# A change to a kernel

A Trainium2 kernel in raw Bass. Each change is traced through the code before it is run; then its result is given, and at the end why.

## The inputs

From the reference program:

~~~python
kernel_name = 'mk_cond_resid_d4_seqx_r8_14c954'
~~~

The reference program's inputs, by name, type and shape:

~~~text
x: float32 [32, 32, 512]
itok_Bx16_0_63: int32 [32, 16]
itok_B_207_1644: int32 [32]
itok_B_2_6: int32 [32]
itok_B_0_23: int32 [32]
itok_B_0_7: int32 [32]
L0_cond_Wq: float32 [4096, 512]
L0_cond_Wk: float32 [1024, 512]
L0_cond_Wv: float32 [1024, 512]
L0_cond_Wo: float32 [512, 4096]
L0_cond_q_norm_w: float32 [128]
L0_cond_k_norm_w: float32 [128]
L0_cond_k_cache: float32 [64, 32, 8, 128]
L0_cond_v_cache: float32 [64, 32, 8, 128]
L1_cond_W_gate: float32 [1376, 512]
L1_cond_W_up: float32 [1376, 512]
L1_cond_W_down: float32 [512, 1376]
L1_cond_A_gate: float32 [1, 16, 16, 512]
L1_cond_B_gate: float32 [1, 16, 1376, 16]
L1_cond_A_up: float32 [1, 16, 16, 512]
L1_cond_B_up: float32 [1, 16, 1376, 16]
L1_cond_A_down: float32 [1, 16, 16, 1376]
L1_cond_B_down: float32 [1, 16, 512, 16]
L2_cond_W: float32 [512, 512]
L2_cond_b: float32 [512]
L2_cond_lora_As: float32 [32, 512, 16]
L2_cond_lora_Bs: float32 [32, 16, 512]
L3_cond_W: float32 [512, 512]
L3_cond_Wr: float32 [8, 512]
L3_cond_A: float32 [8, 16, 512]
L3_cond_B: float32 [8, 512, 16]
~~~

## The kernel

This version passes the check below. Parts that the changes do not touch are left out, as marked.

~~~python
from contextlib import ExitStack
import numpy as np
import concourse.bass as bass
from concourse import mybir
from concourse.alu_op_type import AluOpType as ALU
ACT = mybir.ActivationFunctionType
AX = mybir.AxisListType
F32 = mybir.dt.float32
I32 = mybir.dt.int32
P = 128
B, S, HID = 32, 32, 512
TOK = B * S
TILES = TOK // P
SEQ_PER_TILE = P // S
KT = HID // P
D = 128
HQ, HK = 32, 8
REP = HQ // HK
HALVES = 2
HKH = HK // HALVES
HQH = HQ // HALVES
PAGES, PSIZE, NPP = 64, 32, 16
L = PSIZE * NPP
CHUNKS = L // P
KEYS = L + P
STEPS = HALVES * TILES
PAIRS = SEQ_PER_TILE * HKH
BLOCKS = REP * HKH // 4 + 2
# ... lines 29 to 32 left out
F = 1376
FT = -(-F // P)
FLAST = F - (FT - 1) * P
RANK = 16
SEQ_PER_GROUP = P // RANK
GROUPS = B // SEQ_PER_GROUP
GTOK = TOK // GROUPS
E3 = 8
AR = E3 * RANK + E3
NTOK = 512
# ... lines 43 to 65 left out
        np.arange(0, D, 2, dtype=np.float32) / np.float32(D))).astype(np.float32)
# ... lines 67 to 90 left out
def build(nc, t):
    with ExitStack() as whole:
        def sem(name):
            return whole.enter_context(nc.semaphore(name))
        def sb(scope, name, shape, dt=F32):
            return scope.enter_context(nc.sbuf_tensor(name, shape, dt))
        def ps(scope, name, shape, dt=F32):
            return scope.enter_context(nc.psum_tensor(name, shape, dt))
# ... lines 99 to 104 stand in the diff
        wo = sb(att, "wo", [P, HQH, HID])
        xt = sb(att, "xt", [P, KT, P])
        qT = sb(att, "qT", [P, 2, HKH, SEQ_PER_TILE, P])
        kTn = sb(att, "kTn", [P, 2, HKH, P])
        vN = sb(att, "vN", [P, 2, HKH, D])
        kc = sb(att, "kc", [P, 2, NPP, HKH * PSIZE])
        vc = sb(att, "vc", [P, 2, CHUNKS, HKH * D])
        probs = sb(att, "probs", [P, 2, KEYS])
        pT = sb(att, "pT", [P, 2, KEYS])
        oT = sb(att, "oT", [P, HQH, P])
# ... lines 115 to 120 stand in the diff
        sink = sb(att, "sink", [P, TILES, D])
        sq = sb(att, "sq", [P, 512])
        tq = sb(att, "tq", [P, 512])
# ... lines 124 to 137 stand in the diff
        mm = ps(att, "mm", [P, MM_BANKS, 512])
        seqtok_i = sq[:, 0:TILES].bitcast(I32)
        pos = sq[:, TILES:2 * TILES]
# ... lines 141 to 172 stand in the diff
            return pool_[:, a:a + n]
        w2 = carve(KT * HID).rearrange("p (k h) -> p k h", k=KT)
        a2 = carve(B * KT * RANK).rearrange("p (g k c) -> p g k c", g=GROUPS, k=KT)
        b2 = carve(GROUPS * HID).rearrange("p (g h) -> p g h", g=GROUPS)
        bias2 = carve(KT)
        w3 = carve(KT * HID).rearrange("p (k h) -> p k h", k=KT)
        ar3 = carve(KT * AR).rearrange("p (k c) -> p k c", k=KT)
        b3 = carve(HID)
        lang_i = carve(TILES).bitcast(I32)
        assert off[0] <= 2 * GROUPS * F
        off[0] = 0
        pool_ = act_t[:].rearrange("p f t -> p (f t)")
        lang = carve(TILES)
        route = [carve(TILES * E3).rearrange("p (t e) -> p t e", t=TILES) for _ in range(8)]
        route1 = [carve(TILES) for _ in range(8)]
        hg = carve(TILES * P).rearrange("p (t c) -> p t c", t=TILES)
        hgT = carve(TILES * P).rearrange("p (t c) -> p t c", t=TILES)
        xnat = carve(TILES * HID).rearrange("p (t h) -> p t h", t=TILES)
        res = carve(TILES * HID).rearrange("p (t h) -> p t h", t=TILES)
        const_in = sem("const_in")
        setup_in = sem("setup_in")
        table_in = sem("table_in")
        xt_in = sem("xt_in")
# ... lines 196 to 202 stand in the diff
        block_done = sem("block_done")
        squared = sem("squared")
        summed = sem("summed")
        var_made = sem("var_made")
# ... lines 207 to 210 left out
        roped = sem("roped")
        turned = sem("turned")
# ... lines 213 to 215 left out
        scored = sem("scored")
# ... lines 217 to 224 left out
        pool_went_on = sem("pool_went_on")
        pt_read = sem("pt_read")
        pv_done = sem("pv_done")
# ... lines 228 to 231 left out
        ad_in = sem("ad_in")
        bd_in = sem("bd_in")
        a2_in = sem("a2_in")
        agu_spread = sem("agu_spread")
        ad_spread = sem("ad_spread")
        a2_spread = sem("a2_spread")
        bgu_in = sem("bgu_in")
        agu_in = sem("agu_in")
        wd_in = sem("wd_in")
        wf_in = [sem(f"wf_in{j}") for j in range(2)]
        bf_in = [sem(f"bf_in{j}") for j in range(2)]
        l23_in = sem("l23_in")
        ids_in = sem("ids_in")
        y_turned = sem("y_turned")
        xa_made = sem("xa_made")
        low_done = sem("low_done")
        low_made = sem("low_made")
        gu_done = sem("gu_done")
# ... lines 250 to 268 left out
        def spread_group(raw, group, g, n):
            return (group.rearrange("p k (b r) -> p k b r", b=SEQ_PER_GROUP),
                    raw[:, SEQ_PER_GROUP * g:SEQ_PER_GROUP * (g + 1)].rearrange("p b (k r) -> p k b r", k=n))
        block = whole.enter_context(nc.Block())
        @block.sync
        def _(sp):
            def load_w(n, half):
                sp.dma_start(wqkv[:, n], t["wqkv"][half, n]).then_inc(w_in[n], 16)
            def load_wo(half):
                sp.dma_start(wo[:], t["wo"][half]).then_inc(wo_in, 16)
# ... lines 279 to 295 stand in the diff
            sp.dma_start(ident[:], t["const"][:, C_IDENT:C_IDENT + P]).then_inc(const_in, 16)
            sp.dma_start(keyno[:], t["const"][:, C_KEY:C_KEY + L]).then_inc(const_in, 16)
            sp.dma_start(other[:].rearrange("p a b -> p (a b)"),
                         t["const"][:, C_OTHER:C_OTHER + SEQ_PER_TILE * P]).then_inc(const_in, 16)
            for n in range(1, BLOCKS):
                load_w(n, 0)
# ... lines 302 to 307 stand in the diff
            gather(1, 0, 1)
            with sp.Fori(1, 14) as pair:
                for j in range(2):
                    gather_when_free(2 * pair + j, 0, j)
            for n in range(BLOCKS):
                if n == 4:
                    gather_when_free(28, 0, 0)
                sp.wait_ge(block_done, BLOCKS * (TILES - 1) + n + 1)
                load_w(n, 1)
            for b in range(29, B):
                gather_when_free(b, 0, b % 2)
            for b in range(2):
# ... lines 320 to 401 stand in the diff
            sp.wait_ge(out_sent, 16 * TILES)
        L23_ALL = 16 * (6 + B)
        @block.tensor
        def _(pe):
            def project(n, part, tile, half1):
                b, before = bank_use("block", n, tile=tile)
# ... lines 408 to 415 left out
                if part == 1:
                    last.then_inc(block_done, 1)
            def turn(m, tile):
                b, before = bank_use("turn", m, tile=tile)
                pe.wait_ge(roped, 5 * tile + m + 1)
# ... lines 421 to 423 left out
                last.then_inc(turned, 1)
            def scores(s, k, par):
                b, g = k // HKH, k % HKH
                pe.wait_ge(masked, PAIRS * s + k)
# ... lines 428 to 434 stand in the diff
            def turn_probs(s, k):
                pe.wait_ge(normed, PAIRS * s + k + 1)
                pe.wait_ge(pt_read, PAIRS * s + k)
                for c in range(KEYS // P):
                    last = nc.tensor.transpose(pt_ps[:, c * P:(c + 1) * P], probs[:, k % 2, c * P:(c + 1) * P], ident[:])
                last.then_inc(probs_turned, 1)
            def values(s, k, par):
# ... lines 442 to 447 stand in the diff
                if k == 0:
                    pe.wait_ge(v_read, s + 1)
                nc.tensor.matmul(o_ps[:, 0:P], vN[:, par, g, :], pT[:, k % 2, L:KEYS],
                                 start=False, stop=True).then_inc(pv_done, 1)
# ... lines 452 to 479 left out
            pe.sem_inc(probs_turned, 2)
# ... lines 481 to 495 left out
            pe.wait_ge(y_added, STEPS)
            for tile in range(TILES):
                for k in range(KT):
                    last = nc.tensor.transpose(bank[:, tile, k * P:(k + 1) * P], y[:, tile, k * P:(k + 1) * P], ident[:])
                last.then_inc(y_turned, 1)
            pe.wait_ge(agu_spread, 2 * GROUPS)
            pe.wait_ge(xa_made, TILES)
            for w in range(2):
                for g in range(GROUPS):
                    o = bank[:, 2 * w + g // 2, GTOK * (g % 2):GTOK * (g % 2) + GTOK]
                    for k in range(KT):
                        last = nc.tensor.matmul(o, a_gu[:, w, g, k, :],
# ... lines 508 to 535 stand in the diff
                for f in range(FT):
                    m = P if f < FT - 1 else FLAST
                    last = nc.tensor.matmul(bank[:, g // 2, GTOK * (g % 2):GTOK * (g % 2) + GTOK],
                                            a_d[0:m, g, f, :],
                                            act_t[0:m, f, GTOK * g:GTOK * (g + 1)], start=(f == 0), stop=(f == FT - 1))
                if g % 2 == 1:
                    last.then_inc(low_done, 1)
            pe.wait_ge(wd_in, 16)
            pe.wait_ge(bd_in, 16 * B)
# ... lines 545 to 559 left out
            pe.wait_ge(l23_in, L23_ALL)
            pe.wait_ge(a2_spread, GROUPS)
# ... lines 562 to 612 left out
        def _(act):
            def square(n, tile):
                b, _ = bank_use("block", n, tile=tile)
                act.wait_ge(block_done, BLOCKS * tile + n + 1)
# ... lines 617 to 619 left out
            def read_v(tile, par):
                b, _ = bank_use("block", 5, tile=tile)
                act.wait_ge(block_done, BLOCKS * tile + 6)
# ... lines 623 to 625 left out
                act.sem_inc(bank_free[b], 1)
            def read_turned(m, tile, par):
                b, _ = bank_use("turn", m, tile=tile)
                act.wait_ge(turned, 5 * tile + m + 1)
# ... lines 630 to 633 left out
                else:
                    nc.scalar.copy(kTn[:, par].rearrange("p h t -> p (h t)"), mm[:, b]).then_inc(turn_read, 1)
                act.wait_ge(turn_read, 5 * tile + m + 1)
                act.sem_inc(bank_free[b], 1)
            def exps(s, k):
                act.wait_ge(masked, PAIRS * s + k + 1)
                nc.scalar.activation(probs[:, k % 2], probs[:, k % 2], ACT.Exp, bias=minv[:, k % 2:k % 2 + 1],
                                     scale=-1.0, accum_out=psum_[:, k % 2:k % 2 + 1]).then_inc(exped, 1)
            def read_o(s, k):
                b, g = k // HKH, k % HKH
                act.wait_ge(pv_done, PAIRS * s + k + 1)
# ... lines 645 to 648 left out
            def read_pt(s, k):
                act.wait_ge(probs_turned, 2 + PAIRS * s + k + 1)
                nc.scalar.copy(pT[:, k % 2], pt_ps[:, 0:KEYS]).then_inc(pt_read, 1)
            def load_xt(tile):
                act.wait_ge(block_done, BLOCKS * tile)
# ... lines 654 to 676 left out
                    if k == 12 and load:
                        load_xt(s + 2)
            act.sem_inc(o_free, 1)
            act.sem_inc(oT_free, 1)
# ... lines 681 to 686 stand in the diff
            nc.scalar.activation(sin_t, red[:], ACT.Sin).then_inc(setup_a, 1)
            act.wait_ge(setup_v, 18)
            nc.scalar.activation(cos_t, trig[:], ACT.Sin).then_inc(setup_a, 1)
            act.wait_ge(tables_made, 1)
# ... lines 691 to 699 left out
            exps(0, 1)
            read_pt(0, 0)
            with act.Fori(0, STEPS // 2 - 1) as i:
                step(2 * i, 0)
# ... lines 704 to 712 stand in the diff
                               bank[:, tile].rearrange("p (k t) -> p k t", k=KT)).then_inc(xa_made, 1)
            def silu(f, j, m):
                for n in range(2):
                    act.wait_ge(gu_done, 4 * f + 2 * n + 1)
                    i = 2 * f + n
                    if not isinstance(f, int) or i >= 2:
                        act.wait_ge(act_made, i - 1)
                    nc.scalar.activation(gated[0:m, n, :], bank[0:m, 4 * j + n, :], ACT.Silu).then_inc(silu_done, 1)
# ... lines 721 to 726 left out
            for tile in range(TILES):
                act.wait_ge(x_turned, tile + 1)
                nc.scalar.copy(xnat[:, tile, :], bank[:, 3 + tile % 2, :]).then_inc(xnat_made, 1)
            act.wait_ge(rv, 12)
            nc.scalar.activation(route1[3], route1[2], ACT.Exp).then_inc(ratio_done, 1)
            for h in range(2):
                act.wait_ge(hg_turned, h + 1)
                nc.scalar.copy(hgT[:, 4 * h:4 * h + 4, :], bank[:, 3 + h].rearrange("p (t c) -> p t c", t=4)).then_inc(hgt_made, 1)
        @block.vector
        def _(dve):
            def norm_rows(n, tile):
                b, _ = bank_use("block", n, tile=tile)
                i = 5 * tile + n
                dve.wait_ge(squared, i + 1)
                nc.vector.tensor_reduce(ss, sq[:].rearrange("p (h d) -> p h d", h=4), AX.X, ALU.add).then_inc(summed, 1)
                dve.wait_ge(summed, i + 1)
                nc.vector.tensor_scalar(var, ss, 1.0 / D, ATT_EPS, ALU.mult, ALU.add).then_inc(var_made, 1)
            def scale_rows(n, tile):
                b, _ = bank_use("block", n, tile=tile)
# ... lines 746 to 749 left out
                nc.vector.tensor_tensor(tq[:].rearrange("p (h d) -> p h d", h=4),
                                        mm[:, b].rearrange("p (h d) -> p h d", h=4),
                                        rstd.unsqueeze(2).to_broadcast([P, 4, D]), ALU.mult).then_inc(scaled, 1)
                dve.wait_ge(scaled, i + 1)
                dve.sem_inc(bank_free[b], 1)
            def rope_cos(n, tile):
                i = 5 * tile + n
                dve.wait_ge(roped, i)
                tab = (cosq if n < 4 else cosk)[:, bass.ds(tile % TILES, 1), :].to_broadcast([P, 4, D])
                nc.vector.tensor_tensor(rc[:].rearrange("p (h d) -> p h d", h=4),
                                        tq[:].rearrange("p (h d) -> p h d", h=4), tab, ALU.mult).then_inc(cos_done, 1)
            def make_mask(tile, b):
                i = SEQ_PER_TILE * tile + b
                col = seqlen[:, bass.ds((SEQ_PER_TILE * tile + b) % B, 1)]
                nc.vector.tensor_scalar(mask[:, b % 2, 0:L], keyno[:], col, NEG, ALU.is_ge, ALU.mult).then_inc(mask_made, 1)
                nc.vector.tensor_copy(mask[:, b % 2, L:KEYS], other[:, b, :]).then_inc(mask_made, 1)
            def mask_scores(s, k):
                b = k // HKH
                dve.wait_ge(scored, PAIRS * s + k + 1)
                if k % HKH == 0:
                    dve.wait_ge(mask_made, 2 * (SEQ_PER_TILE * s + b + 1))
                dve.wait_ge(probs_turned, PAIRS * s + k + 1)
                dve.sem_inc(vector_went_on, 1)
                nc.vector.tensor_tensor_reduce(out=probs[:, k % 2], in0=sc[:, 0:KEYS], in1=mask[:, b % 2],
                                               scale=-SCALE, scalar=BIG, op0=ALU.add, op1=ALU.min,
                                               accum_out=minv[:, k % 2:k % 2 + 1]).then_inc(masked, 1)
            def norm_probs(s, k):
                dve.wait_ge(exped, PAIRS * s + k + 1)
                nc.vector.reciprocal(rinv[:, k % 2:k % 2 + 1], psum_[:, k % 2:k % 2 + 1]).then_inc(inverted, 1)
                dve.wait_ge(inverted, PAIRS * s + k + 1)
                nc.vector.tensor_scalar(probs[:, k % 2], probs[:, k % 2], rinv[:, k % 2:k % 2 + 1], None,
                                        ALU.mult).then_inc(normed, 1)
            def add_y(s, last):
                b, _ = bank_use("out", 0, step=s, last=last)
                dve.wait_ge(out_done, s + 1)
                dve.sem_inc(oT_free, 1)
                yt = y[:, bass.ds(s % TILES, 1), :].rearrange("p o h -> p (o h)")
                nc.vector.tensor_tensor(yt, mm[:, b], yt, ALU.add).then_inc(y_added, 1)
                dve.wait_ge(y_added, s + 1)
                dve.sem_inc(bank_free[b], 1)
            def step(s, par, last=False, first=False):
                for k in range(PAIRS):
# ... lines 792 to 806 left out
                    if (k + 2) % HKH == 0:
                        b = (k + 2) // HKH + 1
                        if b < SEQ_PER_TILE:
                            dve.wait_ge(masked, PAIRS * s + k + 2)
                            make_mask(s, b)
                        elif not last:
                            dve.wait_ge(masked, PAIRS * s + k + 2)
                            make_mask(s + 1, b - SEQ_PER_TILE)
                add_y(s, last)
            n_setup = [0]
            def chain(ins):
# ... lines 818 to 824 stand in the diff
            halfd = D // 2
            a3, t3 = (x[:].rearrange("p (t f) -> p t f", t=TILES) for x in (ang, turns))
            chain(nc.vector.tensor_tensor(a3, pos.unsqueeze(2).to_broadcast([P, TILES, halfd]),
                                          freq.unsqueeze(1).to_broadcast([P, TILES, halfd]), ALU.mult))
            def reduce_angle(dst, quarter):
                chain(nc.vector.tensor_scalar(turns[:], ang[:], 1.0 / (2.0 * PI), quarter, ALU.mult, ALU.add))
                chain(nc.vector.tensor_scalar(turns[:], turns[:], ROUND, -ROUND, ALU.add, ALU.add))
                src = ang
                for part in (TWO_PI_1, TWO_PI_2, TWO_PI_3):
                    chain(nc.vector.scalar_tensor_tensor(out=dst[:], in0=turns[:], scalar=-part, in1=src[:],
# ... lines 835 to 843 left out
            for ctab, stab, w in ((cosq, sinq, wq_row), (cosk, sink, wk_row)):
                lo = w[:, 0:halfd].unsqueeze(1).to_broadcast([P, TILES, halfd])
                hi = w[:, halfd:D].unsqueeze(1).to_broadcast([P, TILES, halfd])
                chain(nc.vector.tensor_tensor(ctab[:, :, 0:halfd], c3, lo, ALU.mult))
                chain(nc.vector.tensor_tensor(ctab[:, :, halfd:D], c3, hi, ALU.mult))
                chain(nc.vector.scalar_tensor_tensor(out=stab[:, :, 0:halfd], in0=s3, scalar=-1.0, in1=hi,
# ... lines 850 to 855 stand in the diff
            make_mask(0, 0)
            make_mask(0, 1)
            for n in range(5):
                norm_rows(n, 0)
# ... lines 860 to 862 left out
            norm_probs(0, 0)
            mask_scores(0, 1)
            with dve.Fori(0, STEPS // 2 - 1) as i:
                step(2 * i, 0)
# ... lines 867 to 875 stand in the diff
                                      bank[:, tile].rearrange("p (k t) -> p k t", k=KT)).then_inc(xa_made, 1)
            own2 = own[:].unsqueeze(1).to_broadcast([P, 2, GTOK])
            def keep_own(i, src, dst, scale, done, made):
                dve.wait_ge(done, i)
                nc.vector.scalar_tensor_tensor(out=dst.rearrange("p (g t) -> p g t", g=2),
                                               in0=src.rearrange("p (g t) -> p g t", g=2), scalar=scale, in1=own2,
                                               op0=ALU.mult, op1=ALU.mult).then_inc(made, 1)
# ... lines 883 to 886 left out
            def gate_times_up(f, j, m):
                for n in range(2):
                    dve.wait_ge(gu_done, 4 * f + 2 * n + 2)
                    dve.wait_ge(silu_done, 2 * f + n + 1)
                    nc.vector.tensor_tensor(act_t[0:m, bass.ds(f, 1), NTOK * n:NTOK * (n + 1)].rearrange("p o t -> p (o t)"),
                                            gated[0:m, n, :], bank[0:m, 4 * j + 2 + n, :], ALU.mult).then_inc(act_made, 1)
# ... lines 893 to 900 left out
            for c in range(KT):
                for n in range(2):
                    i = 2 * c + n
                    dve.wait_ge(down_done, i + 1)
                    nc.vector.tensor_tensor(xB[:, c, NTOK * n:NTOK * (n + 1)], bank[:, (i + 2) % 8, :],
                                            xA[:, c, NTOK * n:NTOK * (n + 1)], ALU.add).then_inc(xb_made, 1)
            for h in range(2):
                keep_own(h + 1, bank[:, h, :], low[:, 1, NTOK * h:NTOK * (h + 1)], 2.0, low2_done, low2_made)
            dve.wait_ge(l23_in, L23_ALL)
            for c in range(KT):
                for n in range(2):
# ... lines 912 to 915 left out
                    nc.vector.scalar_tensor_tensor(out=xA[:, c, NTOK * n:NTOK * (n + 1)], in0=bank[:, (i + 2) % 8, :],
                                                   scalar=bias2[:, c:c + 1], in1=xB[:, c, NTOK * n:NTOK * (n + 1)],
                                                   op0=ALU.add, op1=ALU.add).then_inc(x2_made, 1)
# ... lines 919 to 928 left out
            m1, m2, diff, ratio, den, w1, w2_, first = route1
# ... lines 930 to 933 left out
            for tile in range(TILES):
                c0 = AR * (tile % 3) + E3 * RANK
                ins = nc.vector.scalar_tensor_tensor(out=logits[:, tile, :], in0=bias[:, tile, :], scalar=5.0,
# ... lines 937 to 949 left out
            dve.sem_inc(rv, 1)
# ... lines 951 to 966 left out
            for tile in range(TILES):
                dve.wait_ge(lin3_done, tile + 1)
                dve.wait_ge(xnat_made, tile + 1)
                nc.vector.tensor_tensor(res[:, tile, :], bank[:, 5 + tile % 3, :], xnat[:, tile, :], ALU.add).then_inc(res_made, 1)
        @block.gpsimd
        def _(pool):
            def root(i):
                pool.wait_ge(var_made, i + 1)
                nc.gpsimd.tensor_tensor(rstd, var, halfs, ALU.pow).then_inc(rstd_made, 1)
            def rope_sin(n, tile):
                i = 5 * tile + n
                half = D // 2
                pool.wait_ge(scaled, i + 1)
                pool.wait_ge(roped, i)
                pool.sem_inc(pool_went_on, 1)
# ... lines 982 to 984 left out
                tab = stab[:, bass.ds(tile % TILES, 1), :]
                nc.gpsimd.tensor_tensor(r3[:, :, 0:half], t3[:, :, half:D],
                                        tab[:, :, 0:half].to_broadcast([P, 4, half]), ALU.mult)
                nc.gpsimd.tensor_tensor(r3[:, :, half:D], t3[:, :, 0:half],
                                        tab[:, :, half:D].to_broadcast([P, 4, half]), ALU.mult).then_inc(sin_done, 1)
                pool.wait_ge(sin_done, i + 1)
# ... lines 991 to 1009 stand in the diff
    import numpy as _np
    import concourse.bacc as _bacc
    from concourse import mybir as _mybir
    from concourse.bass_utils import run_bass_kernel_spmd as _run
    a = {k: _np.asarray(v) for k, v in inputs.items()}
    x = a["x"].reshape(TOK, HID)
    def by_k(w):
        return w.T.reshape(-1, P, w.shape[0]).transpose(1, 0, 2)
# ... lines 1018 to 1022 left out
    def rows_f(w):
        w = _np.pad(w, ((0, f_pad), (0, 0)))
        return w.reshape(FT, P, KT, P).transpose(0, 3, 2, 1)
    def low_rank(w, n):
        return w.reshape(w.shape[0], RANK, n, P).transpose(0, 3, 2, 1).reshape(w.shape[0], P, n * RANK)
    l1 = {k[len("L1_cond_"):]: v for k, v in a.items() if k.startswith("L1_cond_")}
    seq = a["itok_B_207_1644"]
    arrays = {
        "x": x.reshape(TILES, P, HID).transpose(1, 0, 2),
        "xt": x.reshape(TILES, P, KT, P).transpose(0, 3, 2, 1),
        "wqkv": wqkv,
# ... lines 1034 to 1040 stand in the diff
        "qnorm": _np.broadcast_to(a["L0_cond_q_norm_w"][None, :], (P, D)),
# ... lines 1042 to 1050 stand in the diff
        "w2": by_k(a["L2_cond_W"]),
        "bias2": a["L2_cond_b"].reshape(KT, P).T,
        "a2": a["L2_cond_lora_As"].reshape(B, KT, P, RANK).transpose(0, 2, 1, 3).reshape(B, P, KT * RANK),
        "b2": a["L2_cond_lora_Bs"],
        "w3": by_k(a["L3_cond_W"]),
        "ar3": by_k(_np.concatenate([a["L3_cond_A"].reshape(E3 * RANK, HID), a["L3_cond_Wr"]])),
        "b3": a["L3_cond_B"].transpose(0, 2, 1).reshape(E3 * RANK, HID),
# ... lines 1058 to 1064 stand in the diff
    build(nc, t)
    r = _run(nc, [arrays], core_ids=[0])
    return r.results[0]["out"].transpose(1, 0, 2).reshape(B, S, HID)
~~~

## The check

Each version is built for the chip and then run in the instruction-level simulator with its race detector on. The run must end, and the outputs must be finite and agree with the reference within bounds. A version can fail by a data race, a semaphore race, a deadlock, NaN or inf, wrong values, a read of memory that it has not written, or a refusal by the build. The simulator fills memory that was never written with NaN and refuses most reads of bytes that still belong to an earlier tile.

## Change 1, to the kernel above

~~~diff
--- before.py
+++ after.py
@@ -99,6 +99,7 @@
         ident = sb(whole, "ident", [P, P])
         own = sb(whole, "own", [P, GTOK])
         small = sb(whole, "small", [P, 2 * E3])
+        ids = sb(whole, "ids", [1, 2 * B], I32)
         y = sb(whole, "y", [P, TILES, HID])
         att = ExitStack()
         wqkv = sb(att, "wqkv", [P, BLOCKS, KT, 512])
@@ -115,6 +116,15 @@
         mask = sb(att, "mask", [P, 2, KEYS])
         keyno = sb(att, "keyno", [P, L])
         other = sb(att, "other", [P, SEQ_PER_TILE, P])
+        rows = sb(att, "rows", [P, 80])
+        seqlen_i = rows[:, 0:B].bitcast(I32)
+        seqlen = rows[:, B:2 * B]
+        minv, psum_, rinv = rows[:, 64:66], rows[:, 66:68], rows[:, 68:70]
+        rows2 = sb(att, "rows2", [P, 16])
+        ss, var, rstd, halfs = (rows2[:, 4 * j:4 * j + 4] for j in range(4))
+        table = sb(att, "table", [B, NPP], I32)
+        vrow = sb(att, "vrow", [P, HALVES * B, CHUNKS], I32)
+        vrow_now = sb(att, "vrow_now", [P, 2, CHUNKS], I32)
         cosq = sb(att, "cosq", [P, TILES, D])
         sinq = sb(att, "sinq", [P, TILES, D])
         cosk = sb(att, "cosk", [P, TILES, D])
@@ -124,14 +134,6 @@
         rc = sb(att, "rc", [P, 512])
         rs = sb(att, "rs", [P, 512])
         qn = sb(att, "qn", [P, 512])
-        rows = sb(att, "rows", [P, 80])
-        seqlen_i = rows[:, 0:B].bitcast(I32)
-        seqlen = rows[:, B:2 * B]
-        minv, psum_, rinv = rows[:, 64:66], rows[:, 66:68], rows[:, 68:70]
-        ss, var, rstd, halfs = rows[:, 70:74], None, None, None
-        rows2 = sb(att, "rows2", [P, 12])
-        var, rstd, halfs = rows2[:, 0:4], rows2[:, 4:8], rows2[:, 8:12]
-        table = sb(att, "table", [B, NPP], I32)
         sc = ps(att, "sc", [P, 1024])
         pt_ps = ps(att, "pt_ps", [P, 1024])
         o_ps = ps(att, "o_ps", [P, 512])
@@ -141,32 +143,37 @@
         freq = sq[:, 64:128]
         step_ = sq[:, 128:129]
         wq_row, wk_row = sq[:, 129:129 + D], sq[:, 129 + D:129 + 2 * D]
+        vpage_i = probs[:, 0, 512:KEYS].bitcast(I32)
+        vpage = probs[:, 1, 512:KEYS]
         ang, turns, red, trig = tq, rc, rs, qn
         sin_t, cos_t = probs[:, 0, 0:512], probs[:, 1, 0:512]
         att.close()
         rest = ExitStack()
+        b_gu = sb(rest, "b_gu", [P, GROUPS, 2, F])
+        w_f0 = sb(rest, "w_f0", [P, 2, KT, P])
+        sb(rest, "gap0", [P, 256])
         xA = sb(rest, "xA", [P, KT, TOK])
         act_t = sb(rest, "act_t", [P, FT, TOK])
-        n_a = 2 * B * KT * RANK
-        a_gu_raw = act_t[:].rearrange("p f t -> p (f t)")[:, 0:n_a].rearrange("p (w b c) -> p w b c", w=2, b=B)
-        a_gu = act_t[:].rearrange("p f t -> p (f t)")[:, n_a:2 * n_a].rearrange(
-            "p (w g k c) -> p w g k c", w=2, g=GROUPS, k=KT)
-        b_gu = sb(rest, "b_gu", [P, 2, GROUPS, F])
         a_d = sb(rest, "a_d", [P, GROUPS, FT, SEQ_PER_GROUP * RANK])
-        b_d = sb(rest, "b_d", [P, GROUPS, HID])
         w_d = sb(rest, "w_d", [P, FT, HID])
         low = sb(rest, "low", [P, 2, TOK])
-        w_f = sb(rest, "w_f", [P, 2, 2, KT, P])
-        b_f = sb(rest, "b_f", [P, 2, 2, GROUPS, P])
-        gated = sb(rest, "gated", [P, 2, NTOK])
-        ids = sb(rest, "ids", [1, 2 * B], I32)
+        sb(rest, "gap1", [P, 1664])
+        a_gu = sb(rest, "a_gu", [P, 2, GROUPS, KT, SEQ_PER_GROUP * RANK])
+        a_gu_raw = sb(rest, "a_gu_raw", [P, B, 2, KT * RANK])
+        w_f1 = sb(rest, "w_f1", [P, 2, KT, P])
+        w_f = (w_f0, w_f1)
         bank = ps(rest, "bank", [P, 8, 512])
         rest.close()
         xB = y[:].rearrange("p t h -> p (t h)").rearrange("p (k t) -> p k t", k=KT)
         a_d_raw = y[:].rearrange("p t h -> p (t h)")[:, 0:B // 2 * FT * RANK].rearrange("p (b c) -> p b c", b=B // 2)
-        a2_raw = w_f[:].rearrange("p j w k m -> p (j w k m)").rearrange("p (b c) -> p b c", b=B)
+        flat = a_gu[:].rearrange("p w g k c -> p (w g k c)")
+        b_d = flat[:, 0:GROUPS * HID].rearrange("p (g h) -> p g h", g=GROUPS)
+        a2_raw = flat[:, GROUPS * HID:GROUPS * HID + B * KT * RANK].rearrange("p (b c) -> p b c", b=B)
+        flat = a_gu_raw[:].rearrange("p b w c -> p (b w c)")
+        b_f = flat[:, 0:4 * GROUPS * P].rearrange("p (j g w m) -> p j g w m", j=2, g=GROUPS, w=2)
+        gated = flat[:, 4 * GROUPS * P:4 * GROUPS * P + 2 * NTOK].rearrange("p (n t) -> p n t", n=2)
         off = [0]
-        pool_ = b_gu[:].rearrange("p w g f -> p (w g f)")
+        pool_ = b_gu[:].rearrange("p g w f -> p (g w f)")
         def carve(n):
             a = off[0]
             off[0] += n
@@ -196,7 +203,10 @@
         y_in = sem("y_in")
         w_in = [sem(f"w_in{n}") for n in range(BLOCKS)]
         wo_in = sem("wo_in")
-        kv_in = [sem(f"kv_in{j}") for j in range(2)]
+        k_in = [sem(f"k_in{j}") for j in range(2)]
+        v_in = [sem(f"v_in{j}") for j in range(2)]
+        vrow_made = sem("vrow_made")
+        vrow_ready = sem("vrow_ready")
         setup_v = sem("setup_v")
         setup_a = sem("setup_a")
         tables_made = sem("tables_made")
@@ -279,17 +289,20 @@
             def gather(b, half, parity):
                 _, pages = nc.values_load_multi_w_load_instructions(
                     bass.at_runtime_partition(table[0:1, :], b), engines=(mybir.EngineType.SP,),
-                    min_val=0, max_val=PAGES - 1)
+                    min_val=0, max_val=PAGES - 1,
+                    skip_runtime_bounds_check_because="block tables hold page numbers")
                 for j, page in enumerate(pages):
                     sp.dma_start(kc[:, parity, j, :],
                                  t["kcache"][half, bass.ds(page, 1)].rearrange("o d k -> (o d) k")
-                                 ).then_inc(kv_in[parity], 16)
-                    sp.dma_start(vc[PSIZE * (j % 4):PSIZE * (j % 4) + PSIZE, parity, j // 4, :],
-                                 t["vcache"][half, bass.ds(page, 1)].rearrange("o k d -> (o k) d")
-                                 ).then_inc(kv_in[parity], 16)
+                                 ).then_inc(k_in[parity], 16)
             def gather_when_free(b, half, parity):
-                sp.wait_ge(pv_done, HKH * (B * half + b - 1))
+                sp.wait_ge(scored, HKH * (B * half + b - 1))
                 gather(b, half, parity)
+            def adapters(first, count, most):
+                _, found = nc.values_load_multi_w_load_instructions(
+                    ids[0:1, bass.ds(first, count)], engines=(mybir.EngineType.SP,), min_val=0, max_val=most,
+                    skip_runtime_bounds_check_because="adapter numbers are below the adapters' count")
+                return found
             sp.dma_start(table[:], t["table"]).then_inc(table_in, 16)
             sp.dma_start(xt[:], t["xt"][0]).then_inc(xt_in, 16)
             load_w(0, 0)
@@ -302,6 +315,8 @@
             sp.wait_ge(table_in, 16)
             gather(0, 0, 0)
             load_wo(0)
+            sp.dma_start(ids[:], t["ids"]).then_inc(ids_in, 16)
+            sp.wait_ge(ids_in, 16)
             sp.dma_start(own[:], t["const"][:, C_OWN:C_OWN + GTOK]).then_inc(const_in, 16)
             sp.dma_start(small[:], t["const"][:, C_EXPERT:C_EXPERT + 2 * E3]).then_inc(const_in, 16)
             sp.dma_start(y[:], t["x"]).then_inc(y_in, 16)
@@ -320,82 +335,78 @@
                 gather_when_free(b, 1, b)
             sp.wait_ge(out_done, TILES)
             load_wo(1)
-            with sp.Fori(1, B // 2) as pair:
+            with sp.Fori(1, B // 2 - 1) as pair:
                 for j in range(2):
                     gather_when_free(2 * pair + j, 1, j)
+            sp.wait_ge(turned, 5 * STEPS)
+            with sp.Fori(0, GROUPS) as g:
+                for j, r in enumerate(adapters(g * SEQ_PER_GROUP, SEQ_PER_GROUP, 15)):
+                    sp.dma_start(a_gu_raw[:, bass.ds(g * SEQ_PER_GROUP + j, 1)].rearrange("p o w c -> p (o w c)"),
+                                 t["a_gu"][bass.ds(r, 1)].rearrange("o p c -> (o p) c")).then_inc(agu_in, 16)
+            for b in range(B - 2, B):
+                gather_when_free(b, 1, b % 2)
+            def load_f(f, j):
+                sp.dma_start(w_f[j][:].rearrange("p w k m -> p (w k m)"),
+                             t["w_gu"][bass.ds(f, 1)].rearrange("o p c -> (o p) c")).then_inc(wf_in[j], 16)
+            def spread_f(f, j, m):
+                sp.dma_start(b_f[:, j, :, :, 0:m].rearrange("p g w m -> p (g w) m"),
+                             b_gu[:, :, :, bass.ds(f * P, m)].rearrange("p g w m -> p (g w) m")
+                             ).then_inc(bf_in[j], 16)
+            sp.wait_ge(block_done, BLOCKS * STEPS)
+            load_f(0, 0)
+            load_f(1, 1)
+            with sp.Fori(0, GROUPS) as g:
+                for j, r in enumerate(adapters(g * SEQ_PER_GROUP, SEQ_PER_GROUP, 15)):
+                    sp.dma_start(b_gu[RANK * j:RANK * j + RANK, bass.ds(g, 1)].rearrange("p o w f -> p (o w f)"),
+                                 t["b_gu"][bass.ds(r, 1)].rearrange("o p c -> (o p) c")).then_inc(bgu_in, 16)
+            sp.wait_ge(bgu_in, 16 * B)
+            sp.wait_ge(agu_spread, 2 * GROUPS)
+            spread_f(0, 0, P)
+            spread_f(1, 1, P)
             sp.wait_ge(out_done, STEPS)
             sp.wait_ge(y_added, STEPS)
             sp.wait_ge(o_free, STEPS * PAIRS + 1)
-            sp.wait_ge(roped, 5 * STEPS)
-            sp.dma_start(ids[:], t["ids"]).then_inc(ids_in, 16)
-            sp.wait_ge(ids_in, 16)
-            id1 = t["a_gu"]
-            with sp.Fori(0, B) as b:
-                r = sp.value_load(ids[0:1, bass.ds(b, 1)], min_val=0, max_val=15)
-                for w in range(2):
-                    sp.dma_start(a_gu_raw[:, w, bass.ds(b, 1)].rearrange("p o c -> p (o c)"),
-                                 id1[w, bass.ds(r, 1)].rearrange("o p c -> (o p) c")
-                                 ).then_inc(agu_in, 16)
+            sp.dma_start(w_d[:], t["w_d"]).then_inc(wd_in, 16)
+            def load_a_d(h):
+                with sp.Fori(0, GROUPS // 2) as g:
+                    for j, r in enumerate(adapters(g * SEQ_PER_GROUP + h * (B // 2), SEQ_PER_GROUP, 15)):
+                        sp.dma_start(a_d_raw[:, bass.ds(g * SEQ_PER_GROUP + j, 1)].rearrange("p o c -> p (o c)"),
+                                     t["a_d"][bass.ds(r, 1)].rearrange("o p c -> (o p) c")).then_inc(ad_in, 16)
+            sp.wait_ge(y_turned, TILES)
+            load_a_d(0)
+            sp.wait_ge(low_done, 4)
             with sp.Fori(0, GROUPS) as g:
-                for j in range(SEQ_PER_GROUP):
-                    r = sp.value_load(ids[0:1, bass.ds(g * SEQ_PER_GROUP + j, 1)], min_val=0, max_val=15)
-                    for w in range(2):
-                        sp.dma_start(b_gu[RANK * j:RANK * j + RANK, w, bass.ds(g, 1)].rearrange("p o f -> p (o f)"),
-                                     t["b_gu"][w, bass.ds(r, 1)].rearrange("o p c -> (o p) c")
-                                     ).then_inc(bgu_in, 16)
-            def load_f(f, j, m):
-                for w in range(2):
-                    sp.dma_start(w_f[:, j, w], t["w_gu"][w, bass.ds(f, 1)].rearrange("o p k m -> (o p) k m")
-                                 ).then_inc(wf_in[j], 16)
-            def spread_f(f, j, m):
-                for w in range(2):
-                    sp.dma_start(b_f[:, j, w, :, 0:m], b_gu[:, w, :, bass.ds(f * P, m)]).then_inc(bf_in[j], 16)
-            load_f(0, 0, P)
-            load_f(1, 1, P)
-            sp.wait_ge(bgu_in, 16 * 2 * B)
-            spread_f(0, 0, P)
-            spread_f(1, 1, P)
-            sp.dma_start(w_d[:], t["w_d"]).then_inc(wd_in, 16)
-            for h in range(2):
-                if h == 0:
-                    sp.wait_ge(y_turned, TILES)
-                else:
-                    sp.wait_ge(ad_spread, GROUPS // 2)
-                with sp.Fori(0, B // 2) as b:
-                    r = sp.value_load(ids[0:1, bass.ds(b + h * (B // 2), 1)], min_val=0, max_val=15)
-                    sp.dma_start(a_d_raw[:, bass.ds(b, 1)].rearrange("p o c -> p (o c)"),
-                                 t["a_d"][bass.ds(r, 1)].rearrange("o p c -> (o p) c")).then_inc(ad_in, 16)
-            with sp.Fori(0, GROUPS) as g:
-                for j in range(SEQ_PER_GROUP):
-                    r = sp.value_load(ids[0:1, bass.ds(g * SEQ_PER_GROUP + j, 1)], min_val=0, max_val=15)
+                for j, r in enumerate(adapters(g * SEQ_PER_GROUP, SEQ_PER_GROUP, 15)):
                     sp.dma_start(b_d[RANK * j:RANK * j + RANK, bass.ds(g, 1)].rearrange("p o f -> p (o f)"),
                                  t["b_d"][bass.ds(r, 1)].rearrange("o p c -> (o p) c")).then_inc(bd_in, 16)
-            with sp.Fori(1, FT // 2) as i:
-                for j in range(2):
-                    sp.wait_ge(gu_done, 4 * (2 * i + j - 1))
-                    load_f(2 * i + j, j, P)
-                    spread_f(2 * i + j, j, P)
-            sp.wait_ge(gu_done, 4 * (FT - 2))
-            load_f(FT - 1, 0, FLAST)
-            spread_f(FT - 1, 0, FLAST)
+            def next_f(f, j, m):
+                sp.wait_ge(gu_done, 4 * (f - 1))
+                load_f(f, j)
+                spread_f(f, j, m)
+            next_f(2, 0, P)
+            next_f(3, 1, P)
+            sp.wait_ge(ad_spread, GROUPS // 2)
+            load_a_d(1)
+            with sp.Fori(0, GROUPS) as g:
+                for j, r in enumerate(adapters(g * SEQ_PER_GROUP + B, SEQ_PER_GROUP, 31)):
+                    sp.dma_start(a2_raw[:, bass.ds(g * SEQ_PER_GROUP + j, 1)].rearrange("p o c -> p (o c)"),
+                                 t["a2"][bass.ds(r, 1)].rearrange("o p c -> (o p) c")).then_inc(a2_in, 16)
+            with sp.Fori(2, FT // 2) as i:
+                next_f(2 * i, 0, P)
+                next_f(2 * i + 1, 1, P)
+            next_f(FT - 1, 0, FLAST)
             for j in range(2):
-                sp.wait_ge(bf_in[j], 32 * ((FT + 1 - j) // 2))
+                sp.wait_ge(bf_in[j], 16 * ((FT + 1 - j) // 2))
             sp.dma_start(w2, t["w2"]).then_inc(l23_in, 16)
             sp.dma_start(bias2, t["bias2"]).then_inc(l23_in, 16)
+            with sp.Fori(0, GROUPS) as g:
+                for j, r in enumerate(adapters(g * SEQ_PER_GROUP + B, SEQ_PER_GROUP, 31)):
+                    sp.dma_start(b2[RANK * j:RANK * j + RANK, bass.ds(g, 1)].rearrange("p o f -> p (o f)"),
+                                 t["b2"][bass.ds(r, 1)].rearrange("o p c -> (o p) c")).then_inc(l23_in, 16)
             sp.dma_start(w3, t["w3"]).then_inc(l23_in, 16)
             sp.dma_start(ar3, t["ar3"]).then_inc(l23_in, 16)
             sp.dma_start(b3, t["b3"]).then_inc(l23_in, 16)
             sp.dma_start(lang_i, t["lang"]).then_inc(l23_in, 16)
-            sp.wait_ge(gu_done, 4 * FT)
-            with sp.Fori(0, B) as b:
-                r = sp.value_load(ids[0:1, bass.ds(b + B, 1)], min_val=0, max_val=31)
-                sp.dma_start(a2_raw[:, bass.ds(b, 1)].rearrange("p o c -> p (o c)"),
-                             t["a2"][bass.ds(r, 1)].rearrange("o p c -> (o p) c")).then_inc(a2_in, 16)
-            with sp.Fori(0, GROUPS) as g:
-                for j in range(SEQ_PER_GROUP):
-                    r = sp.value_load(ids[0:1, bass.ds(g * SEQ_PER_GROUP + j + B, 1)], min_val=0, max_val=31)
-                    sp.dma_start(b2[RANK * j:RANK * j + RANK, bass.ds(g, 1)].rearrange("p o f -> p (o f)"),
-                                 t["b2"][bass.ds(r, 1)].rearrange("o p c -> (o p) c")).then_inc(l23_in, 16)
             for tile in range(TILES):
                 sp.wait_ge(res_made, tile + 1)
                 sp.dma_start(t["out"][:, tile, :], res[:, tile, :]).then_inc(out_sent, 16)
@@ -428,7 +439,7 @@
                 if k == 0:
                     pe.wait_ge(turn_read, 5 * (s + 1))
                 if g == 0:
-                    pe.wait_ge(kv_in[b % 2], 16 * 2 * NPP * (2 * s + b // 2 + 1))
+                    pe.wait_ge(k_in[b % 2], 16 * NPP * (2 * s + b // 2 + 1))
                 q = qT[:, par, g, b, :]
                 nc.tensor.matmul(sc[:, 0:L], q, kc[:, b % 2, :, PSIZE * g:PSIZE * g + PSIZE], start=True, stop=True)
                 nc.tensor.matmul(sc[:, L:KEYS], q, kTn[:, par, g, :], start=True, stop=True).then_inc(scored, 1)
@@ -442,6 +453,8 @@
                 b, g = k // HKH, k % HKH
                 pe.wait_ge(pt_read, PAIRS * s + k + 1)
                 pe.wait_ge(o_free, PAIRS * s + k + 1)
+                if g == 0:
+                    pe.wait_ge(v_in[b % 2], 16 * CHUNKS * (2 * s + b // 2 + 1))
                 for c in range(CHUNKS):
                     nc.tensor.matmul(o_ps[:, 0:P], vc[:, b % 2, c, D * g:D * g + D],
                                      pT[:, k % 2, c * P:(c + 1) * P], start=(c == 0), stop=False)
@@ -508,28 +521,29 @@
                                                 xA[:, k, GTOK * g:GTOK * (g + 1)], start=(k == 0), stop=(k == KT - 1))
                     if g % 2 == 1:
                         last.then_inc(low_done, 1)
-            def gate_up(f, j, m):
-                pe.wait_ge(wf_in[j], 32 * ((f + 2 - j) // 2) if isinstance(f, int) else 16 * (f + 2 - j))
-                pe.wait_ge(bf_in[j], 32 * ((f + 2 - j) // 2) if isinstance(f, int) else 16 * (f + 2 - j))
+            def gate_up(pair, j, m):
+                pe.wait_ge(wf_in[j], 16 * (pair + 1))
+                pe.wait_ge(bf_in[j], 16 * (pair + 1))
+                f = 2 * pair + j
                 for n in range(2):
                     for w in range(2):
                         o = bank[0:m, 4 * j + 2 * w + n, :]
-                        if not isinstance(f, int) or f >= 2:
+                        if not isinstance(pair, int) or pair >= 1:
                             pe.wait_ge(act_made, 2 * (f - 2) + n + 1)
                         for k in range(KT):
-                            nc.tensor.matmul(o, w_f[:, j, w, k, 0:m], xA[:, k, NTOK * n:NTOK * (n + 1)],
+                            nc.tensor.matmul(o, w_f[j][:, w, k, 0:m], xA[:, k, NTOK * n:NTOK * (n + 1)],
                                              start=(k == 0), stop=False)
                         for g in range(2 * n, 2 * n + 2):
-                            last = nc.tensor.matmul(o[:, GTOK * (g % 2):GTOK * (g % 2) + GTOK], b_f[:, j, w, g, 0:m],
+                            last = nc.tensor.matmul(o[:, GTOK * (g % 2):GTOK * (g % 2) + GTOK], b_f[:, j, g, w, 0:m],
                                                     low[:, w, GTOK * g:GTOK * (g + 1)], start=False, stop=(g == 2 * n + 1))
                         last.then_inc(gu_done, 1)
             pe.wait_ge(low_made, 4)
-            for f in range(2):
-                gate_up(f, f, P)
+            gate_up(0, 0, P)
+            gate_up(0, 1, P)
             with pe.Fori(1, FT // 2) as i:
-                gate_up(2 * i, 0, P)
-                gate_up(2 * i + 1, 1, P)
-            gate_up(FT - 1, 0, FLAST)
+                gate_up(i, 0, P)
+                gate_up(i, 1, P)
+            gate_up(FT // 2, 0, FLAST)
             pe.wait_ge(act_made, 2 * FT)
             pe.wait_ge(ad_spread, GROUPS)
             for g in range(GROUPS):
@@ -681,6 +695,7 @@
             act.dma_start(seqlen_i, t["seqlen"]).then_inc(setup_in, 16)
             act.dma_start(seqtok_i, t["seqtok"]).then_inc(setup_in, 16)
             act.dma_start(sq[:, 64:64 + D // 2 + 1], t["const"][:, C_FREQ:C_FREQ + D // 2 + 1]).then_inc(setup_in, 16)
+            act.dma_start(vpage_i, t["vpages"]).then_inc(setup_in, 16)
             act.dma_start(wq_row, t["qnorm"]).then_inc(setup_in, 16)
             act.dma_start(wk_row, t["knorm"]).then_inc(setup_in, 16)
             act.wait_ge(setup_v, 11)
@@ -704,9 +719,6 @@
                 step(2 * i + 1, 1)
             step(STEPS - 2, 0, load=False)
             step(STEPS - 1, 1, last=True, load=False)
-            act.wait_ge(agu_in, 16 * 2 * B)
-            for g in range(GROUPS):
-                nc.scalar.copy(*spread_group(a_gu_raw[:, 1], a_gu[:, 1, g], g, KT)).then_inc(agu_spread, 1)
             for tile in range(0, TILES, 2):
                 act.wait_ge(y_turned, tile + 1)
                 nc.scalar.copy(xA[:, :, tile * P:(tile + 1) * P],
@@ -818,7 +830,7 @@
                 n_setup[0] += 1
                 ins.then_inc(setup_v, 1)
                 dve.wait_ge(setup_v, n_setup[0])
-            dve.wait_ge(setup_in, 16 * 5)
+            dve.wait_ge(setup_in, 16 * 6)
             chain(nc.vector.tensor_copy(seqlen, seqlen_i))
             chain(nc.vector.tensor_copy(pos, seqtok_i))
             chain(nc.vector.tensor_scalar(pos, pos, step_, None, ALU.add))
@@ -850,6 +862,11 @@
                                                      op0=ALU.mult, op1=ALU.mult))
                 chain(nc.vector.tensor_tensor(stab[:, :, halfd:D], s3, lo, ALU.mult))
             chain(nc.vector.memset(halfs, -0.5))
+            chain(nc.vector.tensor_copy(vpage, vpage_i))
+            chain(nc.vector.tensor_scalar(vpage, vpage, float(PSIZE), step_, ALU.mult, ALU.add))
+            for half in range(HALVES):
+                chain(nc.vector.tensor_scalar(vrow[:, B * half:B * (half + 1)].rearrange("p b c -> p (b c)"), vpage,
+                                              float(half * PAGES * PSIZE), None, ALU.add))
             dve.sem_inc(tables_made, 1)
             dve.wait_ge(const_in, 16 * 5)
             dve.wait_ge(y_in, 16)
@@ -867,9 +884,6 @@
                 step(2 * i + 1, 1)
             step(STEPS - 2, 0)
             step(STEPS - 1, 1, last=True)
-            dve.wait_ge(agu_in, 16 * 2 * B)
-            for g in range(GROUPS):
-                nc.vector.tensor_copy(*spread_group(a_gu_raw[:, 0], a_gu[:, 0, g], g, KT)).then_inc(agu_spread, 1)
             for tile in range(1, TILES, 2):
                 dve.wait_ge(y_turned, tile + 1)
                 nc.vector.tensor_copy(xA[:, :, tile * P:(tile + 1) * P],
@@ -991,19 +1005,51 @@
                 pool.wait_ge(cos_done, i + 1)
                 pool.wait_ge(turned, i)
                 nc.gpsimd.tensor_tensor(qn[:], rc[:], rs[:], ALU.add).then_inc(roped, 1)
+            def gather_v(c, parity):
+                if isinstance(c, int) and c < 2:
+                    nc.gpsimd.tensor_copy(vrow_now[:, parity], vrow[:, c]).then_inc(vrow_ready, 1)
+                else:
+                    pool.wait_ge(pv_done, HKH * (c - 1))
+                    pool.wait_ge(v_in[parity], 16 * CHUNKS * ((c - parity) // 2) if isinstance(c, int) else
+                                 8 * CHUNKS * (c - parity))
+                    pool.sem_inc(pool_went_on, 1)
+                    nc.gpsimd.tensor_copy(vrow_now[:, parity],
+                                          vrow[:, bass.ds(c, 1)].rearrange("p o c -> p (o c)")).then_inc(vrow_ready, 1)
+                pool.wait_ge(vrow_ready, c + 1)
+                pool.sem_inc(pool_went_on, 1)
+                for i in range(CHUNKS):
+                    nc.gpsimd.indirect_dma_start(
+                        out=vc[:, parity, i, :], out_offset=None, in_=t["vcache"],
+                        in_offset=bass.IndirectOffsetOnAxis(ap=vrow_now[:, parity, i:i + 1].bitcast(mybir.dt.uint32), axis=0)
+                    ).then_inc(v_in[parity], 16)
             pool.wait_ge(tables_made, 1)
+            gather_v(0, 0)
             for n in range(5):
                 root(n)
                 rope_sin(n, 0)
+                if n == 0:
+                    gather_v(1, 1)
             with pool.Fori(1, STEPS) as tile:
                 for n in range(5):
                     root(5 * tile + n)
                     rope_sin(n, tile)
+                    if n in (0, 2):
+                        gather_v(SEQ_PER_TILE * tile - 2 + n // 2, n // 2)
+                for j in range(2):
+                    gather_v(SEQ_PER_TILE * tile + j, j)
+            for j in range(2):
+                gather_v(HALVES * B - 2 + j, j)
+            pool.wait_ge(agu_in, 16 * B)
+            for w in range(2):
+                for g in range(GROUPS):
+                    nc.gpsimd.tensor_copy(*spread_group(a_gu_raw[:, :, w], a_gu[:, w, g], g, KT)).then_inc(agu_spread, 1)
             for h in range(2):
                 pool.wait_ge(ad_in, 16 * (B // 2) * (h + 1))
                 for g in range(GROUPS // 2):
                     nc.gpsimd.tensor_copy(*spread_group(a_d_raw, a_d[:, h * GROUPS // 2 + g], g, FT)).then_inc(ad_spread, 1)
             pool.wait_ge(a2_in, 16 * B)
+            for j in range(2):
+                pool.wait_ge(bf_in[j], 16 * ((FT + 1 - j) // 2))
             for g in range(GROUPS):
                 nc.gpsimd.tensor_copy(*spread_group(a2_raw, a2[:, g], g, KT)).then_inc(a2_spread, 1)
 def kernel(**inputs):
@@ -1034,7 +1080,10 @@
         "wo": wo.T.reshape(HALVES, HQH, D, HID).transpose(0, 2, 1, 3),
         "kcache": a["L0_cond_k_cache"].reshape(PAGES, PSIZE, HALVES, HKH, D).transpose(2, 0, 4, 3, 1).reshape(
             HALVES, PAGES, D, HKH * PSIZE),
-        "vcache": a["L0_cond_v_cache"].reshape(PAGES, PSIZE, HALVES, HKH * D).transpose(2, 0, 1, 3),
+        "vcache": a["L0_cond_v_cache"].reshape(PAGES * PSIZE, HALVES, HKH * D).transpose(1, 0, 2).reshape(
+            HALVES * PAGES * PSIZE, HKH * D),
+        "vpages": _np.repeat(a["itok_Bx16_0_63"].reshape(B, CHUNKS, P // PSIZE), PSIZE, axis=2).transpose(2, 0, 1).reshape(
+            P, B * CHUNKS),
         "table": a["itok_Bx16_0_63"],
         "seqlen": _np.broadcast_to(seq[None, :], (P, B)),
         "seqtok": _np.repeat(seq, S).reshape(TILES, P).T,
@@ -1042,9 +1091,9 @@
         "knorm": _np.broadcast_to(a["L0_cond_k_norm_w"][None, :], (P, D)),
         "const": constants(),
         "ids": _np.concatenate([a["itok_B_2_6"], a["itok_B_0_23"]])[None, :],
-        "w_gu": _np.stack([rows_f(l1["W_gate"]), rows_f(l1["W_up"])]),
-        "a_gu": _np.stack([low_rank(l1["A_gate"][0], KT), low_rank(l1["A_up"][0], KT)]),
-        "b_gu": _np.stack([l1["B_gate"][0].transpose(0, 2, 1), l1["B_up"][0].transpose(0, 2, 1)]),
+        "w_gu": _np.stack([rows_f(l1["W_gate"]), rows_f(l1["W_up"])], axis=2).reshape(FT, P, 2 * KT * P),
+        "a_gu": _np.concatenate([low_rank(l1["A_gate"][0], KT), low_rank(l1["A_up"][0], KT)], axis=2),
+        "b_gu": _np.concatenate([l1["B_gate"][0].transpose(0, 2, 1), l1["B_up"][0].transpose(0, 2, 1)], axis=2),
         "w_d": _np.pad(l1["W_down"].T, ((0, f_pad), (0, 0))).reshape(FT, P, HID).transpose(1, 0, 2),
         "a_d": low_rank(_np.pad(l1["A_down"][0], ((0, 0), (0, 0), (0, f_pad))), FT),
         "b_d": l1["B_down"][0].transpose(0, 2, 1),
@@ -1058,7 +1107,7 @@
         "lang": _np.repeat(a["itok_B_0_7"], S).reshape(TILES, P).T,
     }
     arrays = {f"in_{k}": _np.ascontiguousarray(v) for k, v in arrays.items()}
-    nc = _bacc.Bacc("TRN2", target_bir_lowering=False, num_devices=1, dynamic_dma_scratch_size=1024)
+    nc = _bacc.Bacc("TRN2", target_bir_lowering=False, num_devices=1, dynamic_dma_scratch_size=3072)
     t = {k[3:]: nc.dram_tensor(k, v.shape, _mybir.dt.from_np(v.dtype), kind="ExternalInput").ap()
          for k, v in arrays.items()}
     t["out"] = nc.dram_tensor("out", (P, TILES, HID), F32, kind="ExternalOutput").ap()
~~~

### Trace

1. Hunks in order.
- `ids` moves to `whole`.
- `rows`, `rows2`, `table` move up; `vrow`, `vrow_now` are new.
- `vpage_i`/`vpage` alias the tail of `probs`. The `rest` overlay is relaid with two gaps, and `b_d`, `a2_raw`, `b_f`, `gated` become views of `a_gu` and `a_gu_raw`.
- `kv_in` splits into `k_in` and `v_in`; `vrow_made`, `vrow_ready` are new.
- SP: K-only gathers, batched adapter reads, reordered MLP loads.
- PE: `k_in`, `v_in`, pair-based `gate_up`.
- ACT: a `vpages` load, spread removed. DVE: sixth setup DMA, row numbers, spread removed.
- Pool: `gather_v`, `a_gu` spread, `bf_in` waits.
- Host layouts change; DMA scratch goes from 1024 to 3072.

2. Does it fit? `att` in floats: `wo` 12288-20480, `kc` 27136-31232, `vc` to 35328, `probs` to 36608, `pT` to 37888, `oT` to 39936, `mask` to 41216, `keyno`, `other` to 42240, `rows` to 42320, `rows2` to 42336, `table` to 42352, `vrow` to 42608, `vrow_now` to 42616, tables to 46712, work rows to 49272. `rest`: `b_gu` 0-11008, `w_f0` to 12032, gap to 12288, `xA` to 16384, `act_t` to 27648, `a_d` to 33280, `w_d` to 38912, `low` to 40960, gap to 42624, `a_gu` to 46720, `a_gu_raw` to 50816, `w_f1` to 51840. `whole` is 128+256+16+64+4096 = 4560. The sum is 56400 floats, 225600 bytes; with 3072 of scratch, 228672. The Trainium skill gives 224 KiB, 229376 bytes, on a partition. At most 704 bytes remain, taking the scratch as per-partition bytes.

3. Are the V row numbers right? `vpages` puts page `table[b, 4c + p//32]` at partition p, B*CHUNKS = 128 columns, exactly `512:KEYS`. DVE computes page*32 + `step_`, the offset within a sequence also added to `pos`, then adds 0 or 2048. The host's `vcache` has rows half*2048 + page*32 + slot. The largest is 4095, exact in fp32. Six DMAs now feed `setup_in`, and the wait is `16 * 6`. Sin and cos use only columns 0:512 of `probs`. The new chain entries follow the ACT waits 11 and 18, so those counts hold.

4. Does Pool read `vrow` before it exists? `pool.wait_ge(tables_made, 1)` precedes `gather_v(0, 0)`, and DVE increments it after both `vrow` halves are chained. `vrow_now` is read by the DMA after `vrow_ready >= c + 1`; the order is c = 0, 1, then 2,3,4,5 for tile 1, 58..61 for tile 15, then 62, 63. The count is exact.

5. Reuse of `vc` and `vrow_now`. For c=2: `pv_done >= 4` and `v_in[0] >= 64`. For c=3: 8 and 64. For c=30: 116 and 64*15. For c=63: 248 and 64*31. The previous reader is sequence c-2, finished at 4*(c-1). PE's `16 * CHUNKS * (2 * s + b // 2 + 1)` is a full total, and no later increment starts before PE passes it, because `pv_done` from that pass gates the next DMA. No foreign increment can meet the wait.

6. Reuse of `kc`. `scored >= HKH * (B * half + b - 1)` covers sequence b-2. PE waits 256, 512 and so on, sixteen DMAs each. Only `scores` reads `kc`, so `scored` suffices.

7. Can Pool's new waits close a cycle? In tile t it waits for `pv_done` 16(t-1)+4 after rope 0, +8 after rope 2, +12 and +16 after rope 4. Values 8 of step t-1 needs c=4t-2, behind rope 0; values 12 needs c=4t-1, behind rope 2. The printed `load_xt(s + 2)` at k == 12 waits for the next tile's blocks, so projections lie early in the step. DVE enters a step having already normed pair 0, so it runs ahead of values. The exact slots of `turn` and `scale_rows` are in left-out lines; nothing printed makes a cycle. `pool_went_on` gets extra increments; no wait on it is printed.

8. SP order near the end. Pairs 1..14 gather b=2..29 of half 1, then `turned >= 80` is awaited, then b=30, 31. The last turns belong to tile 15, projected during step 14, which uses sequences 56..59; 60 and 61 are requested already. The last turn therefore does not need 62 or 63.

9. Early loads over live memory. `a_gu_raw` covers `sq`, `tq`, `rc`, `rs`, `qn`. `turned` follows `roped`, which follows `cos_done`, `scaled`, `summed`; all those readers are finished. `b_gu` and `w_f0` stay below 12288, inside `wqkv`, after `block_done >= 96`. `w_f1` lies above `att`. The gap keeps `a_gu` clear of `vrow_now`, which ends at 42616. Pool writes `a_gu` over the rope tables after every rope.

10. Removed spreads took ACT and DVE waits on `agu_in` with them. The `xA` writes still follow `y_turned`, and PE begins those transposes after `y_added >= STEPS`, so `wo` and the old PSUM are finished. PE waits `agu_spread >= 8`, and Pool issues 2*4. `w_d` overlaps `vc`, `probs`, `pT`, `oT`; SP waits `out_done`, `y_added` and `o_free >= 257` first.

11. Views over `a_gu` and `a_gu_raw`. `spread_f(0)` waits `agu_spread >= 8`, so raw reads are over before `b_f` is written; `gated` sits at 2048:3072 and its first write follows `gu_done`. `b_d` and `a2_raw` take 2048 floats each and load after `low_done >= 4`, PE's last read of `a_gu`.

12. Weight stream. `gate_up` waits `16 * (pair + 1)`: 16 at first, 48 for f=4 or 5, 96 for f=10. One DMA now feeds each count. `next_f` waits `gu_done` 4 for f=2, 8 for f=3, 36 for f=10, freeing the slot. The last slice is 1280 to 1376. Both sides merge `(g w)` evenly: strides 2F and F, 256 and 128. The final `bf_in` totals are 96 and 80, matching six and five loads.

13. `a_d_raw` half 0 waits `y_turned`, half 1 waits `ad_spread >= 2`; Pool makes 2 per half, PE needs 4. Adapter totals are 32 DMAs for each of `agu_in`, `bgu_in`, `bd_in`, `a2_in`, and 6+32 for `l23_in`. Pool writes `a2` inside `b_gu` only after both `bf_in` totals, so the spread DMAs no longer read there. SP awaits the same before `w2`.

14. Host layouts: `w_gu` becomes (FT, P, 2, KT, P) flattened, `a_gu` is w-major in 128 columns, `b_gu` is w then f in 2F. Each matches its destination order.

15. Forecast: every traced overlay and count closes. The riskiest new access is the indirect write to `vc`, closed by `pool.wait_ge(pv_done, HKH * (c - 1))` with the `v_in` wait after it. Remaining doubt lies in the interleaving in left-out lines and the slack of at most 704 bytes. A pass is expected.

Verdict before the run: it passes the check (chance of passing: 77 in 100).

### Result

The version passed the check.

## Why change 1 passed

A near version failed with a data race:

~~~text
RaceCondition: Single-core race (core 0)
WRITE(b_gu) without proper synchronization with prior op READ(b_gu) that updates bf_in0 to 48, but this WRITE only waited on bf_in0 >= 32. The prior op is SDMA packets on HWDGE queue of SP (qSPDynamicHW) engines 0,1,2,3,4,5,6,7,8,9,10,11,12,13,14,15 (#1217 on engine 0).
Prior Instruction I-2750 :  SP DMACopy out=[dt.float32@a_gu_raw_set:[[4096, 128], [128, 8], [1, 128]]] in=[dt.float32@b_gu_set:R[SP_tmp_2748][[11008, 128], [1376, 8], [1, 128]]] queue=qSPDynamicHW mode=Copy oob_is_err=True cce_op=AluOpType.bypass single_packet=False ant_dge_precooked=False  update:S[bf_in0]+=16
[cut]
~~~

From that version to this one:

~~~diff
--- before.py
+++ after.py
@@ -1049,4 +1049,6 @@
                     nc.gpsimd.tensor_copy(*spread_group(a_d_raw, a_d[:, h * GROUPS // 2 + g], g, FT)).then_inc(ad_spread, 1)
             pool.wait_ge(a2_in, 16 * B)
+            for j in range(2):
+                pool.wait_ge(bf_in[j], 16 * ((FT + 1 - j) // 2))
             for g in range(GROUPS):
                 nc.gpsimd.tensor_copy(*spread_group(a2_raw, a2[:, g], g, KT)).then_inc(a2_spread, 1)
~~~

The weak place is the second low-rank spread. `a2` is carved from `b_gu` right after `w2`: floats 2048 to 4095 of each partition. `spread_f` still reads slices of `b_gu` into `b_f` until the last one. Rows are 1376 floats long, so the slice of f = 4 in group 1, gate, is floats 3264 to 3391, inside `a2`.

In the old order SP waited `gu_done` for `4 * FT` before loading `a2_raw`, so `a2_in` implied that every spread was over. Now `a2_raw` lies in `a_gu` and its loads come before `with sp.Fori(2, FT // 2) as i:`. Behind them `a2_in` says nothing of f = 4 to 10.

The line that holds is Pool's `pool.wait_ge(bf_in[j], 16 * ((FT + 1 - j) // 2))`: 96 for j = 0 and 80 for j = 1, all six and five spreads. The near version lacks just this loop. Its message names the WRITE of `b_gu` against the READ that takes `bf_in0` to 48, the f = 4 spread, with the writer covered to 32 only. That 32 likely comes from f = 0 and f = 2, the two `bf_in[0]` spreads issued before the `a2_raw` loads. The rule, that a read must be complete before its bytes are overwritten, comes from the message.

On a chip. No chip run of this version is shown, and a pass in the simulator leaves that open.

The trace in hindsight. Step 13 decided it: Pool writes `a2` inside `b_gu` "only after both `bf_in` totals". Step 12 has the totals, 96 and 80, which recount correctly. Step 15 ranks the `vc` gather as the riskiest access, whereas the near run failed on `a2`; step 13 had closed that place, though without saying that the moved `a2_raw` loads are what made the wait necessary. The sums of step 2 recount to 225600 bytes and 228672 with scratch; that the build accepts them is now settled, as is the absence of a deadlock in the simulator. Step 7 rested partly on left-out lines of `turn` and `scale_rows`.

To carry over. When a load is moved earlier and its buffer relocated, check which other reads its completion semaphore used to imply, and that the consumer, which writes into a buffer still being read by DMAs, now waits for the last of those DMAs by count.
